# A change to a kernel

A Trainium2 kernel in raw Bass. Each change is traced through the code before it is run; then its result is given, and at the end why.

## The inputs

From the reference program:

~~~python
kernel_name = 'mk_macaron_d1_jaxref_r8_5b4eb3'
~~~

The reference program's inputs, by name, type and shape:

~~~text
L0_attn_u: float32 [8, 512, 128]
L0_attn_W_in: float32 [296, 128]
L0_attn_conv_w: float32 [160, 1, 4]
L0_attn_conv_b: float32 [160]
L0_attn_dt_bias: float32 [8]
L0_attn_A_log: float32 [8]
L0_attn_Dskip: float32 [8]
L0_attn_ln_w: float32 [256]
L0_attn_ln_b: float32 [256]
L0_attn_W_out: float32 [128, 256]
L0_ffn_router_w: float32 [128, 8]
L0_ffn_router_b: float32 [8]
L0_ffn_routed_w1: float32 [8, 128, 64]
L0_ffn_routed_w3: float32 [8, 128, 64]
L0_ffn_routed_w2: float32 [8, 64, 128]
L0_ffn_shared_w1: float32 [2, 128, 64]
L0_ffn_shared_w3: float32 [2, 128, 64]
L0_ffn_shared_w2: float32 [2, 64, 128]
~~~

## The kernel

This version passes the check below. Parts that the changes do not touch are left out, as marked.

~~~python
import concourse.bass as bass
from concourse import mybir
from contextlib import ExitStack
F32 = mybir.dt.float32
F32R = mybir.dt.float32r
BF16 = mybir.dt.bfloat16
ALU = mybir.AluOpType
ACT = mybir.ActivationFunctionType
AX = mybir.AxisListType
P = 128
B, L, D = 8, 512, 128
SEQ_TILES = L // P
TILES = B * SEQ_TILES
E, H, SHARED, TOP = 8, 64, 2, 2
PAIRS = (E + SHARED) // 2
EPS = 1e-5
HEADS, HDIM, STATE, TAPS = 8, 16, 16, 4
CHUNK = 32
BLOCKS = P // CHUNK
CHUNKS = L // CHUNK
HALF = HEADS * HDIM
HGROUPS = HEADS // BLOCKS
# ... lines 23 to 25 left out
        self.engine, self.sem, self.base, self.most, self.n = engine, sem, base, most, 0
# ... lines 27 to 49 left out
class Norm:
    def __init__(self, nc, R, ctx, tag):
        def sb(name, shape):
            return [ctx.enter_context(nc.sbuf_tensor(f"{tag}_{name}{p}", shape, F32)) for p in range(2)]
        self.X, self.mhalf, self.settled = R["X"], R["mhalf"], R["settled"]
# ... lines 55 to 57 left out
        self.own, self.ve_ready, self.rstd_ready, self.xn_ready = (
            ctx.enter_context(nc.semaphore(f"{tag}_{n}")) for n in ("norm_own", "ve_ready", "rstd_ready", "xn_ready"))
    def x(self, s, t):
        return self.X[:, bass.ds(s * SEQ_TILES + t, 1), :]
    def stats(self, dve, s):
        for t in range(SEQ_TILES):
            i = dve.bn_stats(self.stats_of[:, t, :], self.x(s, t))
        i.then_inc(self.own, 1)
    def moments(self, dve, s, p, tiles=range(SEQ_TILES)):
        for t in tiles:
            if t == 0:
                dve.wait_ge(self.own, s * 2 + 1)
                settle(dve, self.settled)
            i = dve.bn_aggr(self.mv[p][:, t, :], self.stats_of[:, t, :])
            if t == SEQ_TILES - 1:
                i.then_inc(self.own, 1)
    def variance(self, dve, s, p):
        dve.wait_ge(self.own, s * 2 + 2)
        dve.tensor_scalar(self.ve[p][:, :], self.mv[p][:, :, 1], EPS, None, ALU.add).then_inc(self.ve_ready, 1)
    def power(self, pool, s, p):
        pool.wait_ge(self.ve_ready, s + 1)
        pool.tensor_tensor(self.rstd[p][:, :], self.ve[p][:, :], self.mhalf, ALU.pow).then_inc(self.rstd_ready, 1)
# ... lines 80 to 87 left out
    def first_moments(self, dve):
        for s in range(2):
            self.stats(dve, s)
            self.moments(dve, s, s)
            self.variance(dve, s, s)
# ... lines 93 to 105 stand in the diff
        biased, eq = sb("biased", [P, SEQ_TILES, E]), sb("eq", [P, SEQ_TILES, E])
        key = sb("key", [P, SEQ_TILES, E])
# ... lines 108 to 129 left out
        bc_ready, h_ready, hh_ready, hl_ready = sem("bc_ready"), sem("h_ready"), sem("hh_ready"), sem("hl_ready")
# ... lines 131 to 138 left out
        def hidden_written(engine, s, c):
            if c == 0:
# ... lines 141 to 157 stand in the diff
        def _(pool):
# ... lines 159 to 161 left out
            def low_part(s, c):
# ... lines 163 to 176 stand in the diff
                    low_part(s - 1, 4)
                low_part(s, 0)
# ... lines 179 to 193 stand in the diff
                act.wait_ge(xT_ready, s + 1)
                act.activation(xh[p][:, :], PT[:, :], ACT.Copy).then_inc(xh_ready, 1)
            def gates_out(s, p):
                act.wait_ge(gTp_ready, s + 1)
                act.activation(gT[p][:, :], PB[0:GROWS, :], ACT.Copy).then_inc(gT_ready, 1)
# ... lines 199 to 203 left out
            def high_part(s, c):
                hidden_written(act, s, c)
                act.wait_ge(down_done, chunk(s, c) + 1 - PAIRS + CREDIT[down_done])
                act.activation(hh[c][:, :], h[c][:, :], ACT.Copy).then_inc(hh_ready, 1)
            def out_copy(s):
                act.wait_ge(down_done, chunk(s, PAIRS) + CREDIT[down_done])
# ... lines 210 to 228 stand in the diff
                high_part(s, 1)
                if not first:
# ... lines 231 to 239 left out
        def _(dve):
# ... lines 241 to 244 left out
            class Gates:
# ... lines 246 to 275 left out
                def weights(self):
# ... lines 277 to 292 left out
            def product(s, p, c):
                n, b = chunk(s, c), buf(p, c)
                dve.wait_ge(sil_ready, n + 1)
                if c == 0:
                    dve.wait_ge(hl_ready, n + 1 - PAIRS + CREDIT[hl_ready])
                out = h[0] if c == 0 else pr[b]
                dve.tensor_tensor(out[:, :], sil[b][:, :], PU[b][:, :], ALU.mult).then_inc(prod_ready, 1)
            def gated(s, p, c):
                n, b = chunk(s, c), buf(p, c)
                dve.wait_ge(prod_ready, n + 1 + CREDIT[prod_ready])
                dve.wait_ge(bc_ready, s * ROUTED + c)
                dve.wait_ge(hl_ready, n + 1 - PAIRS + CREDIT[hl_ready])
                dve.tensor_tensor(h[c][:, :], pr[b][:, :], PB[:, :], ALU.mult).then_inc(h_ready, 1)
            def residual(s):
                dve.wait_ge(back_ready, s + 1 + CREDIT[back_ready])
                seq = X[:, bass.ds(s * SEQ_TILES, SEQ_TILES), :]
# ... lines 309 to 315 stand in the diff
                    dve.wait_ge(loading.x_loaded[s], 16)
                    norm.stats(dve, s)
                    if s:
                        norm.apply(dve, 0, 0)
# ... lines 320 to 341 stand in the diff
            g.largest(1)
# ... lines 343 to 347 left out
            g.denominator()
# ... lines 349 to 368 stand in the diff
                product(s, p, 0)
                norm.stats(dve, s + 2)
# ... lines 371 to 400 left out
                g.weights()
                gated(s, p, 4)
# ... lines 403 to 410 stand in the diff
            def four(out, src, done):
# ... lines 412 to 426 left out
            def gates_turn(s, p):
                pe.wait_ge(spots_ready, s + 1)
                four(lambda cols: PB[0:GROWS, cols], lambda t: spots[p][:, t, :], gTp_ready)
# ... lines 430 to 443 left out
            def down(s, c):
# ... lines 445 to 448 left out
                split_mm(pe, PD[:, :], R["wd_hi"][:, cols], R["wd_lo"][:, cols], hh[c][:, :], hl[c][:, :],
                         c == 0, c == PAIRS - 1).then_inc(down_done, 1)
            def back(s):
                pe.wait_ge(oT_ready, s + 1 + CREDIT[oT_ready])
# ... lines 453 to 470 stand in the diff
                elif not last:
                    x_turn(s + 1, 1 - p)
# ... lines 473 to 479 stand in the diff
                if not first:
# ... lines 481 to 530 left out
def allocate(nc, R, ins, ctx):
    def sb(name, shape, dt=F32):
        return ctx.enter_context(nc.sbuf_tensor(name, shape, dt))
    NU = PAIRS * P
    R["settled"] = ctx.enter_context(nc.semaphore("settled"))
    R["X"] = sb("X", [P, TILES + SEQ_TILES, D])
    R["const"] = sb("const", [P, ins["constants"].shape[1]])
    for name, (at, n) in CONSTANTS.items():
        R[name] = R["const"][:, at:at + n]
# ... lines 540 to 543 left out
        R[name] = sb(name, shape, dt)
    R["bank"] = [ctx.enter_context(nc.psum_tensor(f"bank{k}", [P, 512], F32)) for k in range(8)]
class Loading:
    def __init__(self, nc, R, ins, ctx):
        NU = PAIRS * P
        self.R, self.ins = R, ins
        self.wg, self.wu, self.wd, self.wd_half = (
            ctx.enter_context(nc.sbuf_tensor(f"{n}_in", [P, NU], F32)) for n in ("wg", "wu", "wd", "wd_half"))
        (self.core_in, self.const_in, self.router_in, self.wg_in, self.wu_in, self.wd_in, self.hi_ready, self.halved,
         self.router_split, self.up_split, self.down_split, self.gates_spreader) = (
# ... lines 554 to 563 stand in the diff
        for w, which, loaded in ((self.wg, "w1", self.wg_in), (self.wu, "w3", self.wu_in)):
            v = w[:, :].rearrange("p (e h) -> p e h", h=H)
            sp.dma_start(v[:, 0:SHARED, :], self.ins[f"L0_ffn_shared_{which}"].rearrange("e d h -> d e h")).then_inc(loaded, 16)
            sp.dma_start(v[:, SHARED:, :], self.ins[f"L0_ffn_routed_{which}"].rearrange("e d h -> d e h")).then_inc(loaded, 16)
        for s in range(2, B):
            self.load_x(sp, s)
    def scalar_loads(self, act):
        R, ins = self.R, self.ins
# ... lines 572 to 582 left out
        R = self.R
# ... lines 584 to 606 left out
class MambaWeights:
    def __init__(self, nc, R, ins, ctx):
# ... lines 609 to 611 left out
        def tmp(name, shape, dt=F32):
            return ctx.enter_context(nc.sbuf_tensor(name, shape, dt))
        def sems(names):
            return [ctx.enter_context(nc.semaphore(n)) for n in names.split()]
        self.R, self.ins = R, ins
# ... lines 617 to 626 left out
        sb("cb_x", [P, 1])
        sb("cb_bc", [P, 1])
        self.rz, self.rx, self.rbc, self.rdt = tmp("rz", [P, D]), tmp("rx", [P, D]), tmp("rbc", [P, D]), tmp("rdt", [HEADS, D])
        self.cw_x, self.cw_bc = tmp("cw_x", [P, TAPS]), tmp("cw_bc", [P, TAPS])
        self.tx, self.tbc = tmp("tx", [P, TAPS, D]), tmp("tbc", [P, TAPS, D])
        self.wo_rows, self.wo_raw, self.wo, self.wo_z = (
            tmp("wo_rows", [P, 2 * D]), tmp("wo_raw", [P, 2 * D]), tmp("wo", [P, 2 * D]), tmp("wo_z", [P, D]))
        self.share, self.lnb_cols = tmp("share", [P, P]), tmp("lnb_cols", [P, 2, P])
        self.lnw, self.lnb = tmp("lnw", [P, 2]), tmp("lnb", [P, 2])
        self.alog, self.dskip, self.dcol, self.dcol8 = (
# ... lines 637 to 647 stand in the diff
        dve.memset(self.R["cb_bc"][:, :], 0.0).then_inc(self.cleared, 1)
        dve.memset(self.share[:, :], 1.0 / (2 * HALF))
    def sync(self, sp):
        R, ins = self.R, self.ins
# ... lines 652 to 657 left out
        loads = [(self.wo_rows[:, :], ins["L0_attn_W_out"]), (self.rz[:, :], W_in[0:HALF, :]),
# ... lines 659 to 666 left out
        small = [(self.alog[:, :], row(ins["L0_attn_A_log"])), (self.dskip[:, :], row(ins["L0_attn_Dskip"])),
# ... lines 668 to 671 left out
        self.loads = 16 * len(loads), 16 * len(small)
        sp.wait_ge(self.cleared, 3)
        for dst, src in loads:
# ... lines 675 to 694 stand in the diff
    def scalar_conv(self, act):
        act.wait_ge(self.x_turned, 1)
        act.activation(self.R["wx_hi"][:, :], self.x_bank[:, :], ACT.Copy).then_inc(self.x_high, 1)
        act.wait_ge(self.bc_turned, 1)
# ... lines 699 to 705 stand in the diff
        dve.wait_ge(self.dt_high, 1)
        dve.tensor_tensor(self.R["wdt_parts"][:, HEADS:2 * HEADS], self.dt_bank[:, 0:HEADS],
                          self.R["wdt_parts"][:, 0:HEADS], ALU.subtract).then_inc(self.dt_split, 1)
    def vector_out(self, dve):
        dve.wait_ge(self.wo_turned, 1)
        dve.tensor_copy(self.wo_raw[:, :], self.wo_bank[:, 0:2 * D]).then_inc(self.raw_ready, 1)
        dve.wait_ge(self.raw_ready, 1)
# ... lines 713 to 715 left out
        i.then_inc(self.wo_ready, 1)
    def vector_conv(self, dve):
# ... lines 718 to 724 stand in the diff
        dve.tensor_tensor(self.R["wo_y"][:, :], self.wo[:, 0:D], self.mean_bank[:, 0:D], ALU.subtract)
# ... lines 726 to 732 stand in the diff
        pe.transpose(self.dt_bank[:, 0:HEADS], self.rdt[:, :], ident[0:HEADS, 0:HEADS]).then_inc(self.dt_turned, 1)
# ... lines 734 to 736 left out
        for t in range(TAPS):
            i = pe.transpose(self.x_bank[:, t * P:(t + 1) * P], self.tx[:, t, :], ident)
        i.then_inc(self.x_turned, 1)
# ... lines 740 to 747 stand in the diff
        for j in range(2):
            i = pe.matmul(self.mean_bank[:, D:2 * D], self.lnb_cols[:, j, :], self.wo_raw[:, j * D:(j + 1) * D],
                          start=(j == 0), stop=(j == 1))
# ... lines 751 to 764 stand in the diff
        xn, xn_ready = norm.xn, norm.xn_ready
        xh = [sb(f"xh{p}", [P, PAD + L], F32R) for p in range(2)]
        xl = [sb(f"xl{p}", [P, PAD + L], F32R) for p in range(2)]
# ... lines 768 to 773 left out
        carry = sb("carry", [P, STATE, CHUNKS])
        xc, Cc, Bc = sb("xc", [P, L]), sb("Cc", [NC, L]), sb("Bc", [STATE, L])
        xdt, xdec = sb("xdt", [P, L]), sb("xdec", [P, L])
        XB = sb("XB", [P, SEQ_TILES, BLOCKS, HGROUPS, BLOCKS * HDIM])
# ... lines 778 to 781 left out
        after_chunk, state = sb("after_chunk", [P, STATE, CHUNKS]), sb("state", [P, CHUNKS, STATE])
# ... lines 783 to 789 left out
        PXT, PX, PBT, PST = bk[3], bk[3], bk[3], bk[3]
        PSTT, PYO, PBC, PGR = bk[4], bk[4], bk[4], bk[4]
# ... lines 792 to 800 left out
        (xh_ready, exp_ready, decay_ready, carry_ready, xc_ready, cb_ready, e0_ready, e1_ready, states_copied,
         xb_act, yT_ready) = act_sems = sems(
            "xh_ready exp_ready decay_ready carry_ready xc_ready cb_ready e0_ready e1_ready states_copied xb_act yT_ready")
        (xl_ready, neg_ready, at_ready, ab_ready, totx_ready, xdt_ready, xdec_ready, xb_dve,
         bm_ready, gm_ready, m0_ready, m1_ready, scan_done, yo_ready, yz_ready, ve2_ready, zstats_done,
         x_done) = dve_sems = sems(
            "xl_ready neg_ready at_ready ab_ready totx_ready xdt_ready xdec_ready xb_dve "
# ... lines 808 to 814 stand in the diff
                engine.sem_inc(one, 1)
        def now(engine, *which):
            s, which = which[-1], which[:-1]
            for one in which:
                engine.wait_ge(one, s + 2)
        def before(engine, *which):
            s, which = which[-1], which[:-1]
            for one in which:
                engine.wait_ge(one, s + 1)
# ... lines 824 to 827 left out
        def spread_block(engine, c, b):
            src = xdt[c * CHUNK:(c + 1) * CHUNK, :].rearrange("p (t g b k) -> p t g b k", t=SEQ_TILES, g=HGROUPS,
                                                              b=BLOCKS)[:, :, :, b, :]
            return XB[b * CHUNK:(b + 1) * CHUNK, :, c, :, b * HDIM:(b + 1) * HDIM], src
        block = ctx.enter_context(nc.Block())
# ... lines 833 to 838 stand in the diff
            def spread_decays(s):
# ... lines 840 to 877 left out
        def _(act):
# ... lines 879 to 888 left out
            def carries(s):
                before(act, scan_done, s)
                act.activation(carry[:, :, 1:], PS[:, 257:256 + CHUNKS].rearrange("p (o c) -> p o c", o=1)
                               .to_broadcast([P, STATE, CHUNKS - 1]), ACT.Exp).then_inc(carry_ready, 1)
            def states_copy(s):
                now(act, stt_ready, s)
                before(act, yoff_ready, s)
                act.activation(STs[:, :], PSTT[0:NC, :], ACT.Copy).then_inc(states_copied, 1)
            def y_copy(s):
# ... lines 898 to 907 stand in the diff
                carries(s)
                if not first:
# ... lines 910 to 912 left out
                for g, (seg, m, done) in enumerate(((seg0_ready, m0_ready, e0_ready), (seg1_ready, m1_ready, e1_ready))):
                    now(act, seg, s)
                    before(act, m, s)
# ... lines 916 to 931 stand in the diff
                        dst, src = spread_block(act, c, b)
                        i = act.activation(dst, src, ACT.Copy)
                i.then_inc(xb_act, 1)
            run_steps(act, step)
            states_copy(B - 1)
            y_copy(B - 1)
# ... lines 938 to 949 stand in the diff
                return a[:, :].rearrange("p (h o) -> p h o", o=HDIM)
            def x_low(s, p):
                now(dve, xh_ready, s)
                dve.tensor_tensor(xl[p][:, PAD:], PXT[:, :], xh[p][:, PAD:], ALU.subtract).then_inc(xl_ready, 1)
# ... lines 954 to 1040 left out
            def residual(s):
                now(dve, o_ready, s)
                now(dve, rstd2_ready, s)
                now(dve, bias_added, s)
                for t in range(SEQ_TILES):
                    seq = X[:, bass.ds(s * SEQ_TILES + t, 1), :].rearrange("p o d -> p (o d)")
                    at_col = (t % 2) * 2 * D + HALF
# ... lines 1048 to 1053 stand in the diff
            weights.vector_centre(dve)
            g = TimeSteps(0, 0)
# ... lines 1056 to 1071 left out
            def step(s, p, first, last):
                back = not first
                ahead = not last
# ... lines 1075 to 1130 left out
                dve.tensor_tensor(Bm[:, :, :, :],
# ... lines 1132 to 1134 left out
                                  .to_broadcast([P, SEQ_TILES, BLOCKS, STATE]), ALU.mult).then_inc(bm_ready, 1)
                now(dve, g_ready, s)
                before(dve, g_spread, s)
                dve.tensor_tensor(Gm[:, :, :], tiles(PG, P),
# ... lines 1139 to 1144 stand in the diff
                        i = dve.tensor_copy(dst, src)
# ... lines 1146 to 1151 left out
                dve.tensor_tensor_scan(after_chunk[:, :, :].rearrange("p n c -> p (n c)"),
                                       carry[:, :, :].rearrange("p n c -> p (n c)"), PST[:, 0:STATE * CHUNKS],
                                       0.0, ALU.mult, ALU.add).then_inc(scan_done, 1)
                decayed(s, 1, e1_ready, m1_ready)
# ... lines 1156 to 1172 stand in the diff
            starts(pe, pe_sems)
            def four(out, src, ident, done):
                for t in range(SEQ_TILES):
                    i = pe.transpose(out(t), src(t), ident)
# ... lines 1177 to 1184 stand in the diff
                before(pe, carry_ready, s)
# ... lines 1186 to 1203 left out
            def conv(out, w, p, done):
                for k in range(TAPS):
                    i = split_mm(pe, out, R[f"{w}_hi"][:, tile(k)], R[f"{w}_lo"][:, tile(k)], xh[p][:, k:k + L],
                                 xl[p][:, k:k + L], k == 0, k == TAPS - 1)
                i.then_inc(done, 1)
# ... lines 1209 to 1233 left out
                four(lambda t: PYT[:, tile(t)], lambda t: y[:, tile(t)], R["ident"], yt_ready)
# ... lines 1235 to 1241 left out
            def z_and_output(s, p):
                before(pe, x_done, s)
                for t in range(SEQ_TILES):
                    tt = slice(PAD + t * P, PAD + (t + 1) * P)
                    out = PZ[t // 2][:, (t % 2) * 2 * D:(t % 2 + 1) * 2 * D]
                    pe.matmul(out, xh[p][:, tt], R["wz_hi"][:, :], start=(t % 2 == 0), stop=False, skip_group_check=True)
# ... lines 1248 to 1259 stand in the diff
                if not first:
# ... lines 1261 to 1263 left out
                if first:
                    pe.wait_ge(weights.weights_ready, 1)
                segments(s)
                if not first:
# ... lines 1268 to 1279 stand in the diff
                now(pe, e0_ready, s)
                four(lambda t: PXCT[:, tile(t)], lambda t: xc[:, tile(t)], R["ident"], xt_ready)
# ... lines 1282 to 1318 left out
                i.then_inc(y_ready, 1)
# ... lines 1320 to 1322 left out
            y_turn(B - 1)
# ... lines 1324 to 1339 stand in the diff
    from concourse.bass_utils import run_bass_kernel_spmd
# ... lines 1341 to 1343 left out
    ins = {name: nc.dram_tensor(name, a.shape, mybir.dt.from_np(a.dtype), kind="ExternalInput").ap()
# ... lines 1345 to 1348 left out
~~~

## The check

Each version is built for the chip and then run in the instruction-level simulator with its race detector on. The run must end, and the outputs must be finite and agree with the reference within bounds. A version can fail by a data race, a semaphore race, a deadlock, NaN or inf, wrong values, a read of memory that it has not written, or a refusal by the build. The simulator fills memory that was never written with NaN and refuses most reads of bytes that still belong to an earlier tile. The race detector takes semaphore waits and drains, with what follows from them, as order. Queue order serves between TensorE's matmuls and transposes, except in the row-tile case below; on another engine it does not order a compute instruction's write after an earlier compute instruction's read, whatever the distance. It also counts as data races, when nothing orders them, two engines on one PSUM bank and 32-partition quadrant, reads included; two matmuls from different row tiles of one tiling mode into one bank and quadrant; and two Pool instructions in which different Q7 cores both read or both write the same 16 partitions, the cores being counted from each operand's start partition. A wait on an engine's compute instruction covers its earlier compute instructions. Most reads of SBUF or PSUM bytes last written under another tensor's name are refused, padding included.

## Change 1, to the kernel above

~~~diff
--- before.py
+++ after.py
@@ -93,13 +93,13 @@
     def first_apply(self, dve):
         for s in range(2):
             self.apply(dve, s, s)
-def ffn_phase(nc, tag, R, ins, norm, next_norm, load_x, store_x, weights=None):
+def ffn_phase(nc, tag, R, norm, next_norm, loading, weights, out_dram):
     X, ident = R["X"], R["ident"]
     with ExitStack() as ctx:
         def sb(name, shape, dt=F32):
             return ctx.enter_context(nc.sbuf_tensor(f"{tag}_{name}", shape, dt))
         def sem(name):
-            return ctx.enter_context(nc.semaphore(f"{tag}_{name}"))
+            return R["all_phases"].enter_context(nc.semaphore(f"{tag}_{name}"))
         xn, xn_ready = norm.xn, norm.xn_ready
         xh = [sb(f"xh{p}", [P, L], F32R) for p in range(2)]
         xl = [sb(f"xl{p}", [P, L], F32R) for p in range(2)]
@@ -141,17 +141,16 @@
                 engine.wait_ge(prod_ready, chunk(s, 0) + 1 + CREDIT[prod_ready])
             else:
                 engine.wait_ge(h_ready, s * ROUTED + c)
-        loading = Loading(nc, R, ins, ctx) if load_x else None
         block = ctx.enter_context(nc.Block())
         @block.sync
         def _(sp):
-            if load_x:
+            if loading:
                 loading.sync(sp)
                 weights.sync(sp)
-            if store_x:
+            if out_dram is not None:
                 for s in range(B):
                     sp.wait_ge(x_done, s + 1 + CREDIT[x_done])
-                    sp.dma_start(R["out_dram"][s], X[:, s * SEQ_TILES:(s + 1) * SEQ_TILES, :])\
+                    sp.dma_start(out_dram[s], X[:, s * SEQ_TILES:(s + 1) * SEQ_TILES, :])\
                         .then_inc(stored, 16)
                 sp.wait_ge(stored, 16 * B)
         @block.gpsimd
@@ -163,14 +162,14 @@
                 pool.wait_ge(hh_ready, chunk(s, c) + 1)
                 pool.tensor_tensor(hl[c][:, :], h[c][:, :], hh[c][:, :], ALU.subtract).then_inc(hl_ready, 1)
             pool.sem_inc(hl_ready, CREDIT[hl_ready])
-            if load_x:
+            if loading:
                 pool.wait_ge(loading.core_in, 16)
                 norm.power(pool, 0, 0)
                 norm.power(pool, 1, 1)
                 loading.pool_router(pool)
                 loading.pool_up(pool)
             softmax_power(0)
-            if load_x:
+            if loading:
                 loading.pool_down(pool)
             def step(s, p, first, last):
                 if not first:
@@ -179,15 +178,18 @@
                 if not last:
                     norm.power(pool, s + 2, p)
                 low_part(s, 1)
+                if last and next_norm:
+                    next_norm.power(pool, 0, 0)
                 low_part(s, 2)
                 if not last:
                     softmax_power(s + 1)
+                if last and next_norm:
+                    next_norm.power(pool, 1, 1)
                 low_part(s, 3)
+                if last and weights:
+                    weights.taps(pool)
             run_steps(pool, step)
             low_part(B - 1, 4)
-            if next_norm:
-                for s in range(2):
-                    next_norm.power(pool, s, s)
         @block.scalar
         def _(act):
             def x_high(s, p):
@@ -210,19 +212,22 @@
                 act.wait_ge(back_ready, s + CREDIT[back_ready])
                 act.activation(oT[:, :], PD[:, :], ACT.Copy).then_inc(oT_ready, 1)
             act.sem_inc(oT_ready, CREDIT[oT_ready])
-            if load_x:
+            if loading:
                 loading.scalar_loads(act)
                 loading.scalar_router(act)
             x_high(0, 0)
-            if load_x:
+            if loading:
                 loading.scalar_weights(act)
             def step(s, p, first, last):
                 silu(s, p, 0)
-                gates_out(s, p)
+                if not first:
+                    gates_out(s, p)
                 if not last:
                     x_high(s + 1, 1 - p)
                 if not first:
                     high_part(s - 1, 4)
+                if first:
+                    gates_out(s, p)
                 silu(s, p, 1)
                 high_part(s, 0)
                 silu(s, p, 2)
@@ -309,7 +314,7 @@
                 dve.tensor_tensor(seq, seq, PT[:, :].rearrange("p (t d) -> p t d", d=D), ALU.add).then_inc(x_done, 1)
             for one_sem in (prod_ready, x_done):
                 dve.sem_inc(one_sem, CREDIT[one_sem])
-            if load_x:
+            if loading:
                 dve.memset(X[:, TILES:, :], 0.0)
                 weights.clear(dve)
                 for s in range(2):
@@ -320,22 +325,22 @@
                     norm.moments(dve, s, s)
                     norm.variance(dve, s, s)
             x_low(0, 0)
-            if load_x:
+            if loading:
                 dve.wait_ge(loading.core_in, 16)
                 dve.wait_ge(loading.router_in, 32)
             g = Gates(0, 0)
             g.logits()
             g.largest(0)
-            if load_x:
+            if loading:
                 norm.apply(dve, 1, 1, [0])
             g.equal(0)
-            if load_x:
+            if loading:
                 norm.apply(dve, 1, 1, [1])
             g.order()
-            if load_x:
+            if loading:
                 norm.apply(dve, 1, 1, [2])
             g.first_of()
-            if load_x:
+            if loading:
                 norm.apply(dve, 1, 1, [3])
             g.mark(0)
             g.remove()
@@ -349,20 +354,33 @@
             g.weights()
             g.parts()
             g.place()
-            if load_x:
-                for s in range(2, B):
-                    dve.wait_ge(loading.x_loaded[s], 16)
+            if loading:
+                dve.wait_ge(loading.x_loaded[2], 16 * (B - 2))
             def step(s, p, first, last):
                 if last:
+                    ahead = next_norm is not None
                     product(s, p, 0)
-                    if next_norm:
-                        next_norm.first_moments(dve)
-                    for c in range(1, PAIRS):
-                        product(s, p, c)
-                        gated(s, p, c)
-                        if c == 3:
-                            residual(s - 1)
-                    if next_norm:
+                    if ahead:
+                        next_norm.stats(dve, 0)
+                    product(s, p, 1)
+                    if ahead:
+                        next_norm.moments(dve, 0, 0)
+                    gated(s, p, 1)
+                    if ahead:
+                        next_norm.variance(dve, 0, 0)
+                        next_norm.stats(dve, 1)
+                    product(s, p, 2)
+                    if ahead:
+                        next_norm.moments(dve, 1, 1)
+                    gated(s, p, 2)
+                    if ahead:
+                        next_norm.variance(dve, 1, 1)
+                    product(s, p, 3)
+                    residual(s - 1)
+                    gated(s, p, 3)
+                    product(s, p, 4)
+                    gated(s, p, 4)
+                    if ahead:
                         next_norm.first_apply(dve)
                     return
                 g = Gates(s + 1, 1 - p)
@@ -403,8 +421,6 @@
                 g.parts()
                 g.place()
             run_steps(dve, step)
-            if weights:
-                weights.taps(dve)
             residual(B - 1)
         @block.tensor
         def _(pe):
@@ -453,18 +469,19 @@
                 four(lambda cols: PT[:, cols], lambda t: oT[:, t * P:(t + 1) * P], back_ready)
             for one_sem in (down_done, back_ready):
                 pe.sem_inc(one_sem, CREDIT[one_sem])
-            if load_x:
+            if loading:
                 pe.wait_ge(loading.core_in, 16)
             pe.wait_ge(xn_ready, 1)
             four(lambda cols: PT[:, cols], lambda t: xn[0][:, t, :], xT_ready)
-            if load_x:
+            if loading:
                 pe.wait_ge(loading.router_split, 1)
             router(0, 0)
-            if load_x:
+            if loading:
                 pe.wait_ge(loading.up_split, 2)
             def step(s, p, first, last):
                 up(s, p, 0)
-                gates_turn(s, p)
+                if not first:
+                    gates_turn(s, p)
                 if first:
                     pe.wait_ge(xn_ready, 2)
                     four(lambda cols: PT[:, cols], lambda t: xn[1][:, t, :], xT_ready)
@@ -473,7 +490,9 @@
                 if not first:
                     down(s - 1, 2)
                 up(s, p, 1)
-                if first and load_x:
+                if first:
+                    gates_turn(s, p)
+                if first and loading:
                     pe.wait_ge(loading.gates_spreader, 1)
                     pe.wait_ge(loading.down_split, 1)
                 gates_spread(s, p, 1)
@@ -554,10 +573,10 @@
             ctx.enter_context(nc.semaphore(n)) for n in (
                 "core_in", "const_in", "router_in", "wg_in", "wu_in", "wd_in", "hi_ready", "halved", "router_split",
                 "up_split", "down_split", "gates_spreader"))
-        self.x_loaded = [ctx.enter_context(nc.semaphore(f"x_loaded{s}")) for s in range(B)]
+        self.x_loaded = [ctx.enter_context(nc.semaphore(f"x_loaded{s}")) for s in range(3)]
         self.x_dram = ins["L0_attn_u"].rearrange("b (t p) d -> b p t d", p=P)
     def load_x(self, sp, s):
-        sp.dma_start(self.R["X"][:, s * SEQ_TILES:(s + 1) * SEQ_TILES, :], self.x_dram[s]).then_inc(self.x_loaded[s], 16)
+        sp.dma_start(self.R["X"][:, s * SEQ_TILES:(s + 1) * SEQ_TILES, :], self.x_dram[s]).then_inc(self.x_loaded[min(s, 2)], 16)
     def sync(self, sp):
         self.load_x(sp, 0)
         self.load_x(sp, 1)
@@ -637,11 +656,11 @@
             tmp("alog", [P, HEADS]), tmp("dskip", [P, HEADS]), tmp("dcol", [P, 1]), tmp("dcol8", [P, HEADS]))
         (self.cleared, self.rows_in, self.small, self.own_skip, self.dt_turned, self.dt_high, self.dt_split, self.x_turned,
          self.bc_turned, self.wo_turned, self.x_high, self.bc_high, self.z_high, self.raw_ready, self.wo_ready,
-         self.mean_ready, self.wo_z_ready, self.z_turned, self.rate_exp, self.weights_ready, self.rate_ready) = sems(
+         self.mean_ready, self.wo_z_ready, self.z_turned, self.rate_exp, self.weights_ready, self.rate_ready, self.conv_split, self.taps_ready) = sems(
             "cleared rows_in small own_skip dt_turned dt_high dt_split x_turned bc_turned wo_turned x_high bc_high z_high "
-            "raw_ready wo_ready mean_ready wo_z_ready z_turned rate_exp weights_ready rate_ready")
+            "raw_ready wo_ready mean_ready wo_z_ready z_turned rate_exp weights_ready rate_ready conv_split taps_ready")
         bk = R["bank"]
-        self.x_bank, self.bc_bank, self.wo_bank, self.z_bank, self.mean_bank, self.dt_bank = bk[0], bk[2], bk[5], bk[4], bk[6], bk[7]
+        self.x_bank, self.bc_bank, self.wo_bank, self.z_bank, self.mean_bank, self.dt_bank = bk[0], bk[2], bk[5], bk[7], bk[6], bk[7]
     def clear(self, dve):
         dve.memset(self.rbc[:, :], 0.0).then_inc(self.cleared, 1)
         dve.memset(self.cw_bc[:, :], 0.0).then_inc(self.cleared, 1)
@@ -675,20 +694,23 @@
             sp.dma_start(dst, src).then_inc(self.rows_in, 16)
         for dst, src in small:
             sp.dma_start(dst, src).then_inc(self.small, 16)
-    def taps(self, dve):
+    def taps(self, engine):
+        engine.wait_ge(self.rows_in, self.loads[0])
+        for t in range(TAPS):
+            engine.tensor_scalar(self.tx[:, t, :], self.rx[:, :], self.cw_x[:, t:t + 1], None, ALU.mult)
+            i = engine.tensor_scalar(self.tbc[:, t, :], self.rbc[:, :], self.cw_bc[:, t:t + 1], None, ALU.mult)
+        i.then_inc(self.taps_ready, 1)
+    def vector_skip(self, dve):
         R = self.R
-        dve.wait_ge(self.rows_in, self.loads[0])
         dve.wait_ge(self.small, self.loads[1])
         dve.tensor_tensor(self.dcol8[:, :], self.dskip[:, :], R["head_of"], ALU.mult).then_inc(self.own_skip, 1)
-        for t in range(TAPS):
-            dve.tensor_scalar(self.tx[:, t, :], self.rx[:, :], self.cw_x[:, t:t + 1], None, ALU.mult)
-            dve.tensor_scalar(self.tbc[:, t, :], self.rbc[:, :], self.cw_bc[:, t:t + 1], None, ALU.mult)
+        dve.tensor_copy(self.lnb_cols[:, :, :], self.lnb[:, :].rearrange("p (j o) -> p j o", o=1).to_broadcast([P, 2, P]))
         dve.wait_ge(self.own_skip, 1)
         dve.tensor_reduce(self.dcol[:, :], self.dcol8[:, :], AX.X, ALU.add).then_inc(self.own_skip, 1)
-        dve.tensor_copy(self.lnb_cols[:, :, :], self.lnb[:, :].rearrange("p (j o) -> p j o", o=1).to_broadcast([P, 2, P]))
         dve.wait_ge(self.own_skip, 2)
         dve.tensor_scalar(R["skip"][:, :], R["ident"], self.dcol[:, 0:1], None, ALU.mult)
     def scalar_rate(self, act):
+        act.wait_ge(self.small, self.loads[1])
         act.activation(self.alog[:, :], self.alog[:, :], ACT.Exp).then_inc(self.rate_exp, 1)
         act.wait_ge(self.dt_turned, 1)
         act.activation(self.R["wdt_parts"][:, 0:HEADS], self.dt_bank[:, 0:HEADS], ACT.Copy).then_inc(self.dt_high, 1)
@@ -699,7 +721,7 @@
         act.activation(self.R["wbc_hi"][:, :], self.bc_bank[:, :], ACT.Copy).then_inc(self.bc_high, 1)
     def scalar_z(self, act):
         act.wait_ge(self.z_turned, 1)
-        act.activation(self.R["wz_hi"][:, :], self.z_bank[:, 0:P + D], ACT.Copy).then_inc(self.z_high, 1)
+        act.activation(self.R["wz_hi"][:, :], self.z_bank[:, 2 * D:4 * D], ACT.Copy).then_inc(self.z_high, 1)
     def vector_rate(self, dve):
         dve.wait_ge(self.rate_exp, 1)
         dve.tensor_scalar(self.R["decay_rate"][:, :], self.alog[:, :], -1.0, None, ALU.mult).then_inc(self.rate_ready, 1)
@@ -718,7 +740,8 @@
         dve.wait_ge(self.x_high, 1)
         dve.tensor_tensor(self.R["wx_lo"][:, :], self.x_bank[:, :], self.R["wx_hi"][:, :], ALU.subtract)
         dve.wait_ge(self.bc_high, 1)
-        dve.tensor_tensor(self.R["wbc_lo"][:, :], self.bc_bank[:, :], self.R["wbc_hi"][:, :], ALU.subtract)
+        dve.tensor_tensor(self.R["wbc_lo"][:, :], self.bc_bank[:, :], self.R["wbc_hi"][:, :], ALU.subtract)\
+            .then_inc(self.conv_split, 1)
     def vector_centre(self, dve):
         dve.wait_ge(self.mean_ready, 1)
         dve.tensor_tensor(self.wo_z[:, :], self.wo[:, D:2 * D], self.mean_bank[:, 0:D], ALU.subtract).then_inc(self.wo_z_ready, 1)
@@ -726,7 +749,7 @@
         dve.tensor_copy(self.R["out_bias"][:, :], self.mean_bank[:, D:2 * D])
     def vector_z(self, dve):
         dve.wait_ge(self.z_high, 1)
-        dve.tensor_tensor(self.R["wz_lo"][:, :], self.z_bank[:, 0:P + D], self.R["wz_hi"][:, :], ALU.subtract)\
+        dve.tensor_tensor(self.R["wz_lo"][:, :], self.z_bank[:, 2 * D:4 * D], self.R["wz_hi"][:, :], ALU.subtract)\
             .then_inc(self.weights_ready, 1)
     def turn(self, pe):
         ident = self.R["ident"]
@@ -740,8 +763,9 @@
         for t in range(TAPS):
             i = pe.transpose(self.bc_bank[:, t * P:(t + 1) * P], self.tbc[:, t, :], ident)
         i.then_inc(self.bc_turned, 1)
-        pe.transpose(self.z_bank[:, 0:P], self.rz[:, :], ident)
     def centre(self, pe):
+        pe.wait_ge(self.dt_split, 1)
+        pe.transpose(self.z_bank[:, 2 * D:3 * D], self.rz[:, :], self.R["ident"])
         pe.wait_ge(self.wo_ready, 1)
         for j in range(2):
             pe.matmul(self.mean_bank[:, 0:D], self.share[:, :], self.wo[:, j * D:(j + 1) * D], start=(j == 0), stop=(j == 1))
@@ -751,14 +775,14 @@
         i.then_inc(self.mean_ready, 1)
     def z_to_output(self, pe):
         pe.wait_ge(self.wo_z_ready, 1)
-        pe.matmul(self.z_bank[:, P:P + D], self.rz[:, :], self.wo_z[:, :], start=True, stop=True).then_inc(self.z_turned, 1)
+        pe.matmul(self.z_bank[:, 3 * D:4 * D], self.rz[:, :], self.wo_z[:, :], start=True, stop=True).then_inc(self.z_turned, 1)
 def mamba_phase(nc, R, norm, next_norm, weights):
     X, bk = R["X"], R["bank"]
     with ExitStack() as ctx:
         def sb(name, shape, dt=F32):
             return ctx.enter_context(nc.sbuf_tensor(f"m_{name}", shape, dt))
         def sems(names):
-            return [ctx.enter_context(nc.semaphore(f"m_{n}")) for n in names.split()]
+            return [R["all_phases"].enter_context(nc.semaphore(f"m_{n}")) for n in names.split()]
         TH = SEQ_TILES * HEADS
         NC = BLOCKS * STATE
         PAD = TAPS - 1
@@ -808,7 +832,7 @@
             "bm_ready gm_ready m0_ready m1_ready scan_done yo_ready yz_ready ve2_ready zstats_done x_done")
         (r0_ready, r1_ready, cm_ready, rstd2_ready, bias_added, state_ready) = pool_sems = sems(
             "r0_ready r1_ready cm_ready rstd2_ready bias_added state_ready")
-        own_time, own_out, own_decay = sems("own_time own_out own_decay")
+        own_time, own_out, own_decay, pads_cleared, xb_cleared = sems("own_time own_out own_decay pads_cleared xb_cleared")
         TIME_OPS, OUT_OPS = 15, 2
         def starts(engine, made):
             for one in made:
@@ -833,6 +857,12 @@
         @block.gpsimd
         def _(pool):
             starts(pool, pool_sems)
+            for p in range(2):
+                pool.memset(xh[p][:, 0:PAD].bitcast(F32), 0.0)
+                pool.memset(xl[p][:, 0:PAD].bitcast(F32), 0.0)
+            pool.memset(carry[:, :, 0:1], 0.0)
+            pool.memset(state[:, 0:1, :], 0.0).then_inc(pads_cleared, 1)
+            pool.memset(XB[:, :, :, :, :], 0.0).then_inc(xb_cleared, 1)
             def out_power(s):
                 now(pool, ve2_ready, s)
                 pool.tensor_tensor(rstd2[:, :], ve2[:, :], R["mhalf"], ALU.pow).then_inc(rstd2_ready, 1)
@@ -898,10 +928,22 @@
                 now(act, yt_ready, s)
                 before(act, o_ready, s)
                 act.activation(yT[:, :], PYT[:, :], ACT.Copy).then_inc(yT_ready, 1)
+            def x_out(s):
+                now(act, x_ready, s)
+                before(act, y_ready, s)
+                act.activation(xc[:, :], PX[:, :], ACT.Silu, bias=R["cb_x"][:, 0:1]).then_inc(xc_ready, 1)
+            def bc_out(s):
+                now(act, bc_ready, s)
+                before(act, cm_ready, s)
+                act.activation(Cc[:, :], PBC[0:NC, :], ACT.Silu, bias=R["cb_bc"][0:NC, 0:1])
+                act.activation(Bc[:, :], PBC[NC:NC + STATE, :], ACT.Silu, bias=R["cb_bc"][NC:NC + STATE, 0:1])\
+                    .then_inc(cb_ready, 1)
             weights.scalar_rate(act)
             x_high(0, 0)
             weights.scalar_conv(act)
             dt_exp(0)
+            x_out(0)
+            bc_out(0)
             weights.scalar_z(act)
             def step(s, p, first, last):
                 decays(s, p)
@@ -916,16 +958,12 @@
                     act.activation(Eg[g][:, :], PSEG[g][:, :], ACT.Exp).then_inc(done, 1)
                 if not last:
                     dt_exp(s + 1)
-                now(act, x_ready, s)
-                before(act, y_ready, s)
-                act.activation(xc[:, :], PX[:, :], ACT.Silu, bias=R["cb_x"][:, 0:1]).then_inc(xc_ready, 1)
-                if not first:
+                if not first:
+                    x_out(s)
                     y_copy(s - 1)
-                now(act, bc_ready, s)
-                before(act, cm_ready, s)
-                act.activation(Cc[:, :], PBC[0:NC, :], ACT.Silu, bias=R["cb_bc"][0:NC, 0:1])
-                act.activation(Bc[:, :], PBC[NC:NC + STATE, :], ACT.Silu, bias=R["cb_bc"][NC:NC + STATE, 0:1])\
-                    .then_inc(cb_ready, 1)
+                    bc_out(s)
+                else:
+                    act.wait_ge(xb_cleared, 1)
                 now(act, xdt_ready, s)
                 for c in range(BLOCKS // 2, BLOCKS):
                     for b in range(BLOCKS):
@@ -938,12 +976,6 @@
         @block.vector
         def _(dve):
             starts(dve, dve_sems)
-            dve.memset(XB[:, :, :, :, :], 0.0)
-            dve.memset(state[:, 0:1, :], 0.0)
-            dve.memset(carry[:, :, 0:1], 0.0)
-            for p in range(2):
-                dve.memset(xh[p][:, 0:PAD].bitcast(F32), 0.0)
-                dve.memset(xl[p][:, 0:PAD].bitcast(F32), 0.0)
             def heads(a, at):
                 return a[:, at:at + TH].rearrange("p (h o) -> p h o", o=1).to_broadcast([P, TH, HDIM])
             def per_head(a):
@@ -1048,6 +1080,7 @@
                     i = dve.scalar_tensor_tensor(seq, PZ[t // 2][:, at_col:at_col + D], rstd2[:, t:t + 1], seq,
                                                  ALU.mult, ALU.add)
                 i.then_inc(x_done, 1)
+            weights.vector_skip(dve)
             weights.vector_rate(dve)
             weights.vector_out(dve)
             x_low(0, 0)
@@ -1139,6 +1172,8 @@
                                   R["causal_block"].rearrange("p (o l) -> p o l", o=1).to_broadcast([P, SEQ_TILES, P]),
                                   ALU.mult).then_inc(gm_ready, 1)
                 before(dve, y_ready, s)
+                if first:
+                    dve.wait_ge(xb_cleared, 1)
                 for c in range(BLOCKS // 2):
                     for b in range(BLOCKS):
                         dst, src = spread_block(dve, c, b)
@@ -1156,17 +1191,21 @@
                 z_stats(s)
                 if ahead:
                     norm.apply(dve, s + 2, p)
-                else:
-                    next_norm.first_moments(dve)
             run_steps(dve, step)
-            next_norm.first_apply(dve)
+            next_norm.stats(dve, 0)
+            next_norm.moments(dve, 0, 0)
+            next_norm.variance(dve, 0, 0)
             states_part(B - 1, 1)
+            next_norm.stats(dve, 1)
             y_sum(B - 1)
+            next_norm.moments(dve, 1, 1)
+            next_norm.variance(dve, 1, 1)
             for t in range(SEQ_TILES):
                 y_stats(B - 1, t)
             for t in range(SEQ_TILES):
                 y_moments(B - 1, t)
             y_variance(B - 1)
+            next_norm.first_apply(dve)
             residual(B - 1)
         @block.tensor
         def _(pe):
@@ -1177,8 +1216,10 @@
                 i.then_inc(done, 1)
             def x_turn(s, p):
                 pe.wait_ge(xn_ready, s + 1)
-                if not isinstance(s, int) or s > 0:
+                if not isinstance(s, int) or s > 1:
                     before(pe, scan_done, s - 1)
+                elif s == 1:
+                    now(pe, xc_ready, 0)
                 four(lambda t: PXT[:, tile(t)], lambda t: xn[p][:, t, :], R["ident"], xT_ready)
             def times(s, p):
                 now(pe, xl_ready, s)
@@ -1248,12 +1289,16 @@
                     pe.matmul(out, xh[p][:, tt], R["wz_lo"][:, :], start=False, stop=False, skip_group_check=True)
                     i = pe.matmul(out, xl[p][:, tt], R["wz_hi"][:, :], start=False, stop=True, skip_group_check=True)
                 i.then_inc(z_ready, 1)
+            pe.wait_ge(weights.taps_ready, 1)
             weights.turn(pe)
             x_turn(0, 0)
             weights.centre(pe)
-            pe.wait_ge(weights.dt_split, 1)
             times(0, 0)
+            pe.wait_ge(weights.conv_split, 1)
+            pe.wait_ge(pads_cleared, 1)
+            conv(PX[:, :], "wx", 0, x_ready)
             weights.z_to_output(pe)
+            conv(PBC[:, :], "wbc", 0, bc_ready)
             sums(0)
             totals(0)
             def step(s, p, first, last):
@@ -1268,12 +1313,12 @@
                     states_out(s - 1)
                 if not last:
                     times(s + 1, 1 - p)
-                conv(PX[:, :], "wx", p, x_ready)
-                if not first:
+                if not first:
+                    conv(PX[:, :], "wx", p, x_ready)
                     now(pe, e1_ready, s)
                     y_turn(s - 1)
-                before(pe, yo_ready, s)
-                conv(PBC[:, :], "wbc", p, bc_ready)
+                    before(pe, yo_ready, s)
+                    conv(PBC[:, :], "wbc", p, bc_ready)
                 if not first:
                     output(s - 1)
                 now(pe, xc_ready, s)
@@ -1324,16 +1369,13 @@
             output(B - 1)
 def program(nc, ins, out):
     with ExitStack() as ctx:
-        R = {}
-        out_dram = out.rearrange("b (t p) d -> b p t d", p=P)
-        R["out_dram"] = [out_dram[s] for s in range(B)]
+        R = {"all_phases": ctx}
         allocate(nc, R, ins, ctx)
         norms = [Norm(nc, R, ctx, tag) for tag in ("ffn1", "mamba", "ffn2")]
-        with ExitStack() as mamba_ctx:
-            weights = MambaWeights(nc, R, ins, mamba_ctx)
-            ffn_phase(nc, "ffn1", R, ins, norms[0], norms[1], True, False, weights)
-            mamba_phase(nc, R, norms[1], norms[2], weights)
-        ffn_phase(nc, "ffn2", R, ins, norms[2], None, False, True)
+        loading, weights = Loading(nc, R, ins, ctx), MambaWeights(nc, R, ins, ctx)
+        ffn_phase(nc, "ffn1", R, norms[0], norms[1], loading, weights, None)
+        mamba_phase(nc, R, norms[1], norms[2], weights)
+        ffn_phase(nc, "ffn2", R, norms[2], None, None, None, out.rearrange("b (t p) d -> b p t d", p=P))
 def kernel(**inputs):
     import numpy as np
     import concourse.bacc as bacc
~~~

### Trace

1. Hunks in order.
 - `ffn_phase` signature changes; ffn and mamba semaphores move to `R["all_phases"]`.
 - `load_x`/`store_x` become `loading`/`out_dram`.
 - Pool in the ffn: the `next_norm.power` calls move into the last step, and `weights.taps(pool)` is added.
 - Act and PE in the ffn: `gates_out` and `gates_turn` come later in the first step.
 - DVE in the ffn: one wait for x loads 2..7; next-norm work is interleaved in the last step; taps is removed.
 - `x_loaded` shrinks to 3 semaphores.
 - `z_bank` moves from bank 4 to bank 7, columns 256:512. `conv_split` and `taps_ready` are added; `vector_skip` is split off.
 - Mamba: pads, carry, state and XB are cleared on Pool (`pads_cleared`, `xb_cleared`). Sequence 0's convolutions and their act reads move to the prologue. The next-norm work moves after the loop.
 - `program`: Loading and MambaWeights live for the whole kernel.

2. Space and semaphores. Loading adds four [P,640] fp32 tensors, 4 x 2560 = 10 KiB, to the later phases. The total cannot be formed from printed lines, but the large visible tensors (X 18 KiB, XB 2048 x 4 = 8 KiB, xh/xl about 8 KiB) are far below 208 KiB. Semaphores: mamba has 11 + 18 + 6 + 5 plus PE's, weights 23, loading 15, norms 12, plus two ffn sets. That looks like under 200, against the 256 on the core, of which some are reserved.

3. `x_loaded[2]` takes six DMAs of 16 and the only wait printed is `16 * (B - 2)` = 96. The Trainium skill warns that partial counts mix DMAs on a shared semaphore; 96 is the full sum, so all have landed.

4. Next norm in ffn1's last step. `own`: stats(0) gives 1, moments(0) waits 1 and gives 2, variance(0) waits 2, then stats(1) rewrites the single `stats_of`. Is that write ordered after bn_aggr's read? Yes, through variance(0)'s wait at 2. Then 3, 4 and variance(1) at 4. Pool: low_part(7,1) needs gated(7,1); power(0) needs variance(0), right after gated 1; low_part(7,2) needs gated 2; power(1) needs variance(1), next. The `hl_ready` needed by gated(7,4) belongs to (6,4), Pool's first item in the step. No cycle.

5. Taps on Pool. All operands are SBUF and start at partition 0, so the same Q7 core serves the same partitions. `rbc` and `cw_bc` are cleared by DVE, SP waits `cleared` 3, and the row DMAs follow, so `rows_in` covers the clears. The old code also waited `small` before the taps. Are `cw_x` and `cw_bc` in `loads` or in `small`? The deciding entries are left out. The visible `small` entries are alog and dskip. This stays an open risk. `self.loads` is set in the sync body, traced before gpsimd.

6. Other readers of `small`: `scalar_rate` waits before Exp on alog. `vector_skip` waits before dskip and lnb. PE reads `lnb_cols` after `wo_ready`, a DVE increment later than `vector_skip`. PE gets tx/tbc through `taps_ready`, whose increment is on the last tap.

7. First ffn step. PE: up 0, x turn of 1, up 1, gates_turn. Act: silu 0, x_high(1), gates_out, silu 1. Up 1 uses the other buffer and needs no silu 1; gates_out needs spots, placed by DVE before its loop. gates_spread(1) still follows gates_turn, so its order in PB is unchanged. No cycle.

8. Mamba prologue cycle check. PE: turn, x_turn(0), centre (dt_split, wo_ready), times (xl_ready), conv PX (conv_split), z_to_output (wo_z_ready), conv PBC, sums. DVE: skip, rate (gives dt_split), out, x_low, centre (gives wo_z_ready), first time steps, conv split, the other time steps. Act: rate, x_high, scalar_conv, dt_exp, x_out(0), bc_out(0), scalar_z. scalar_z needs z_turned, issued before conv PBC. vector_z needs z_high, which depends on nothing from sums. The prologue runs through.

9. Bank 3. conv PX(0) overwrites PXT(0): x_low(0) comes before `conv_split` on DVE and itself waits xh_ready, so both reads are done. x_turn(1) overwrites PX(0): `now(pe, xc_ready, 0)` waits for 2, i.e. act's read. After x_turn(1) no conv PX stands in step 0; can PBT hit PXT(1) under a reader? times(1) precedes it and waits `xl_ready` of 1. For sequence 2, `scan_done` applies as before.

10. Bank 4. conv PBC(0) no longer shares with z. Later writers should come after a cb_ready wait on PE; that line is left out but its order in the step is unchanged.

11. Bank 7. dt in columns 0:8 is read by act (dt_high), then DVE (dt_split); centre waits dt_split before the z transpose. The z matmul has start=True; per the Trainium skill that clears bits, not data, so columns 256:384 survive. Do times, sums or totals write bank 7 while act or DVE reads z? Their bank is left out. The old weight banks were 0, 2, 5, 4, 6, 7, leaving 1 and 3 for early work; 3 is PXT, so bank 1 is the natural home of PS. segments(0) still waits weights_ready, which follows both z reads. Probably closed.

12. Pool clears. conv reads pads after `pads_cleared`. DVE's scan reads `carry[:, :, 0:1]`, but its PST input comes from PE after that wait, so it is ordered. XB: act and DVE each wait `xb_cleared` before their first block copy. The memsets keep `.bitcast(F32)` and start at partition 0.

13. Mamba tail. DVE: stats/moments/variance(0), states_part(7), stats(1), y_sum(7), moments/variance(1), y_variance(7), first_apply, residual(7). stats(1) comes after variance(0)'s wait at 2. Now ve_ready 2 needs y_sum(7). If Pool issued power(1) before the state work of sequence 7 that y_sum needs, a cycle would form; Pool's order is left out. If the state copy sits in the step after scan_done, or the powers sit late, it closes. first_apply waits only for rstd; out_power(7) needs y_variance, now ahead of first_apply, so either order of those two works.

14. Weighing. No printed line gives a fault. The open places are cw under `small` (a race), bank 7 sharing (a race) and Pool's tail order (a deadlock). The riskiest new access is conv PX(0) in bank 3, closed by `conv_split` before it and `now(pe, xc_ready, 0)` after it. The forecast is that the version passes.

Verdict before the run: it passes the check (chance of passing: 73 in 100).

### Result

The version passed the check.

## Why change 1 passed

A near version failed with a data race:

~~~text
RaceCondition: Single-core race (core 0)
READ(alog) without proper synchronization with prior op WRITE(alog) that updates small to 16, but this READ only waited on small >= 0. The prior op is SDMA packets on HWDGE queue of SP (qSPDynamicHW) engines 0,1,2,3,4,5,6,7,8,9,10,11,12,13,14,15 (#33 on engine 0).
Prior Instruction I-86 :  SP DMACopy out=[dt.float32@alog_set:[[8, 128], [1, 8]]] in=[dt.float32@L0_attn_A_log_set:[[0, 128], [1, 8]]] queue=qSPDynamicHW mode=Copy oob_is_err=True cce_op=AluOpType.bypass single_packet=False ant_dge_precooked=True  update:S[small]+=16
[cut]
~~~

From that version to this one (the hunks that bear on the fault; 15 others are left out):

~~~diff
--- before.py
+++ after.py
@@ -713,4 +711,5 @@
         dve.tensor_scalar(R["skip"][:, :], R["ident"], self.dcol[:, 0:1], None, ALU.mult)
     def scalar_rate(self, act):
+        act.wait_ge(self.small, self.loads[1])
         act.activation(self.alog[:, :], self.alog[:, :], ACT.Exp).then_inc(self.rate_exp, 1)
         act.wait_ge(self.dt_turned, 1)
~~~

The easiest place to break was the first read of `alog` on the scalar queue. Before the change, the ffn1 vector code ran `taps`, which held `dve.wait_ge(self.small, self.loads[1])`. The scalar read came only in the next phase, after that block. The change splits `taps`: its Pool part waits only for `rows_in`, and the `small` wait moves to `vector_skip`, in the mamba block on the vector queue. That wait no longer stands before the scalar Exp. `scalar_rate` therefore needs its own `act.wait_ge(self.small, self.loads[1])`.

The near version lacks exactly that line. Its message names READ(alog) with "only waited on small >= 0" against the SP DMA I-86 that writes `alog_set`. The 15 other hunks between the two versions are not printed; this one is enough to explain the message.

The deciding rule is in the check and the Trainium skill's DMA page: data has landed only once a waiter has seen the full completion count, and another engine's wait in the same block orders nothing here. On a chip the missing wait would leave the Exp free to read stale bytes if the DMA were late; not run. `vector_rate` reads `alog` behind `rate_exp`, so it follows the repaired wait.

The trace in hindsight. The forecast was right. Step 6 decided it: "`scalar_rate` waits before Exp on alog" is the protection the near run shows to be needed, though the step did not say that moving the wait out of ffn1 made it necessary. Steps 5, 11 and 13 rested on left-out lines, step 11 on a guess about bank 1, and step 7's buffer claim on the unseen `buf`. The pass settles for the simulator that the taps' inputs were ordered, that bank 7 had no conflict and that the Pool tail did not deadlock. Step 2 counted Loading's 10 KiB but left out that the MambaWeights tensors now also live through ffn2; the build accepted the total.

To carry over. When a function holding a DMA wait is split or moved to another engine or phase, list every reader of what that semaphore covers and check that each queue still has a path from the full count to its first read.
